# A change to a kernel

A Trainium2 kernel in raw Bass. Each change is traced through the code before it is run; then its result is given, and at the end why.

## The inputs

From the reference program:

~~~python
kernel_name = 'mk_macaron_d1_jaxref_r8_cc437e'
_drawn_inputs = setup_inputs
def setup_inputs(seed: int=0):
    np.random.seed(seed)
    _w = jnp.asarray
    def _L0_attn_setup():
        import jax, jax.numpy as jnp
        import numpy as np
        B, S, HID, NH, BS = (1, 256, 128, 16, 64)
        D = HID // NH
        THRESH = 0.01
        SCALE = D ** (-0.5)
        key = jax.random.key(seed)
        ks = jax.random.split(key, 5)
        wscale = 1.0 / np.sqrt(HID)
        x = jax.random.normal(ks[0], (B, S, HID), dtype=jnp.float32)
        wq = jax.random.normal(ks[1], (HID, HID), dtype=jnp.float32) * wscale
        wk = jax.random.normal(ks[2], (HID, HID), dtype=jnp.float32) * wscale
        wv = jax.random.normal(ks[3], (HID, HID), dtype=jnp.float32) * wscale
        wo = jax.random.normal(ks[4], (HID, HID), dtype=jnp.float32) * wscale
        return {'x': x, 'wq': wq, 'wk': wk, 'wv': wv, 'wo': wo}
    _L0_attn_in = _L0_attn_setup()
    def _L0_ffn_setup():
        import jax, jax.numpy as jnp
        import numpy as np
        TOPK = 4
        key = jax.random.key(seed)
        ks = jax.random.split(key, 9)
        B, T, D = (4, 256, 128)
        E, H = (32, 128)
        HS = H * TOPK
        s = lambda k, shape, fan: jax.random.normal(k, shape, dtype=jnp.float32) / np.sqrt(fan)
        return {'x': jax.random.normal(ks[0], (B, T, D), dtype=jnp.float32), 'router_w': s(ks[1], (E, D), D), 'router_bias': jnp.zeros((E,), dtype=jnp.float32), 'gate_w': s(ks[2], (E, H, D), D), 'up_w': s(ks[3], (E, H, D), D), 'down_w': s(ks[4], (E, D, H), H), 'sgate_w': s(ks[5], (HS, D), D), 'sup_w': s(ks[6], (HS, D), D), 'sdown_w': s(ks[7], (D, HS), HS)}
    _L0_ffn_in = _L0_ffn_setup()
    _d = {'L0_attn_x': _L0_attn_in['x'], 'L0_attn_wq': _L0_attn_in['wq'], 'L0_attn_wk': _L0_attn_in['wk'], 'L0_attn_wv': _L0_attn_in['wv'], 'L0_attn_wo': _L0_attn_in['wo'], 'L0_ffn_router_w': _L0_ffn_in['router_w'], 'L0_ffn_router_bias': _L0_ffn_in['router_bias'], 'L0_ffn_gate_w': _L0_ffn_in['gate_w'], 'L0_ffn_up_w': _L0_ffn_in['up_w'], 'L0_ffn_down_w': _L0_ffn_in['down_w'], 'L0_ffn_sgate_w': _L0_ffn_in['sgate_w'], 'L0_ffn_sup_w': _L0_ffn_in['sup_w'], 'L0_ffn_sdown_w': _L0_ffn_in['sdown_w']}
    _x0 = _d['L0_attn_x']
    _d['L0_attn_x'] = jax.random.normal(jax.random.fold_in(jax.random.key(seed), 1), (8, 512, 128), dtype=_x0.dtype)
    del _x0
    return _d
def setup_inputs(seed=0):
    import zlib
    import numpy as np
    out = dict(_drawn_inputs(seed))
    spreads = {'L0_ffn_router_bias': (0.0, 0.1)}
    factors = {}
    for name, (base, spread) in spreads.items():
        noise = np.random.default_rng([zlib.crc32(name.encode()), seed]).standard_normal(out[name].shape)
        drawn = base * np.exp(spread * noise) if base else spread * noise
        out[name] = jnp.asarray(drawn.astype(out[name].dtype))
    for name, factor in factors.items():
        out[name] = (out[name] * factor).astype(out[name].dtype)
    return out
~~~

## The kernel

This version passes the check below. Parts that the changes do not touch are left out, as marked.

~~~python
import concourse.bass as bass
from concourse import mybir
from contextlib import ExitStack
FP32 = mybir.dt.float32
BF16 = mybir.dt.bfloat16
U32 = mybir.dt.uint32
I32 = mybir.dt.int32
ALU = mybir.AluOpType
ACT = mybir.ActivationFunctionType
AX = mybir.AxisListType.X
P = 128
D = 128
NH, HD = 16, 8
# ... lines 14 to 18 left out
E, K, H, HS = 32, 4, 128, 512
# ... lines 20 to 23 left out
        self.engine, self.sem, self.n, self.off = engine, sem, 0, 0
# ... lines 25 to 41 left out
def build(nc, x, wqkv, wo, rw, rb, wgu, wd, sg, su, sd, out):
    T = x.shape[0]
    NB = T // 4
    CH = 2
    CT = T // CH
    TG = CT // 4
    BLK = (CT * P * K + E * (P - 1)) // P
# ... lines 49 to 51 left out
    with ctx:
        def sb(name, shape, dt=FP32):
            return ctx.enter_context(nc.sbuf_tensor(name, shape, dt))
        def sem(name):
            return ctx.enter_context(nc.semaphore(name))
# ... lines 57 to 61 left out
        X = sb("X", [P, T, D])
# ... lines 63 to 71 left out
        identf = sb("identf", [P, P])
# ... lines 73 to 85 left out
        arena_g = sb("arena_g", [P, CT * K * D])
        arena_n = sb("arena_n", [P, T * D])
        arena_o = sb("arena_o", [P, 2 * NH * 4 * 72])
        HC = CT // 2
        G0 = arena_g[:, :].rearrange("p (t k d) -> p t k d", t=CT, k=K)
        G1 = [m[:, 0:HC * K * D].rearrange("p (t k d) -> p t k d", t=HC, k=K) for m in (wd_s, arena_o)]
# ... lines 92 to 96 left out
        XNT = arena_n
        XN = arena_o[:, 0:T * D].rearrange("p (t d) -> p t d", t=T)
# ... lines 99 to 108 left out
        beside_xn = Carve(arena_o, T * D)
# ... lines 110 to 122 left out
        OH = beside_xn.take(K * E * CT // 2, BF16).rearrange("p (k e t) -> p k e t", k=K, e=E)
        OHP = work_g.take(K * E * CT).rearrange("p (k e t) -> p k e t", k=K, e=E)
# ... lines 125 to 127 left out
        topw = sb("topw", [P, CT, K])
        zsum = sb("zsum", [P, CT])
        wsum = sb("wsum", [P, CT])
        GW = [sb(f"GW{c}", [P, CT, K]) for c in range(CH)]
        posf = sb("posf", [P, K, CT])
        pack = sb("pack", [P, GR])
        pos = [sb(f"pos{c}", [P, K, CT], U32) for c in range(CH)]
# ... lines 135 to 154 left out
        qk_hi, qk_mid, qk_lo = ([in_g.take(256, BF16) for n in range(2)] for _ in range(3))
# ... lines 156 to 161 left out
        MN0, MN1, MX0, AL0, MX1, AL1, tmp = (in_n.take(512).rearrange("p (i h j) -> p i h j", i=4, h=NH) for _ in range(7))
# ... lines 163 to 181 left out
        def bank(n):
            return banks[:, n, :]
        s_x = [sem(f"s_x{c}") for c in range(CH)]
        s_w = sem("s_w")
        s_we = sem("s_we")
        s_zero = sem("s_zero")
        s_cst = sem("s_cst")
# ... lines 189 to 194 left out
        f_xn = sem("f_xn")
        f_tx = sem("f_tx")
        f_xnt = sem("f_xnt")
        f_log = sem("f_log")
# ... lines 199 to 205 left out
        f_pos = sem("f_pos")
        h_g = sem("h_g")
        h_s = sem("h_s")
        h_m = sem("h_m")
        h_y = sem("h_y")
        h_x = sem("h_x")
        e_scat = [sem(f"e_scat{c}") for c in range(CH)]
        e_xg = [sem(f"e_xg{s}") for s in range(2)]
        e_tx = sem("e_tx")
        e_xt = sem("e_xt")
        e_gu = sem("e_gu")
        e_s = sem("e_s")
        e_h = sem("e_h")
        e_th = sem("e_th")
        e_ht = sem("e_ht")
# ... lines 221 to 227 stand in the diff
        a_stat = sem("a_stat")
        a_sqrt = sem("a_sqrt")
        a_xa = sem("a_xa")
        a_tx = sem("a_tx")
        a_xt = sem("a_xt")
        a_qk = sem("a_qk")
        a_hi = sem("a_hi")
        a_rest = sem("a_rest")
        a_sum = sem("a_sum")
        a_parts = sem("a_parts")
        a_nat = sem("a_nat")
        a_natc = sem("a_natc")
        a_sd = sem("a_sd")
        a_kmd = sem("a_kmd")
        a_mb = sem("a_mb")
# ... lines 243 to 261 left out
        a_oc = sem("a_oc")
# ... lines 263 to 266 left out
        t_kr = sem("t_kr")
        t_w = sem("t_w")
        t_ao = sem("t_ao")
        t_at = sem("t_at")
        t_atc = sem("t_atc")
        t_op = sem("t_op")
        t_x = sem("t_x")
        s_out = sem("s_out")
        STK = 26 * 16
        AH = 4
        def steps():
            yield None, 0, [(-2, "P"), (-1, "AP"), (0, "BAP")]
            yield 2, 1, [(1, "TBAP"), (2, "TBAP")]
            yield None, 0, [(5, "TBAP"), (6, "TBA"), (7, "TB")]
# ... lines 281 to 286 stand in the diff
            for c in range(CH):
                sp.dma_start(X[:, c * CT:(c + 1) * CT, :], x[c * CT:(c + 1) * CT].rearrange("t p d -> p t d")).then_inc(s_x[c], 16)
            for dst, src in ((rw_s, rw), (rb_s, rb.rearrange("(a e) -> a e", a=1).to_broadcast([P, E])),
                             (sg_s, sg), (su_s, su), (wqkv_s, wqkv), (wo_s, wo)):
                sp.dma_start(dst[:, :], src).then_inc(s_w, 16)
            sp.dma_start(sd_s[:, :, :], sd).then_inc(s_w, 16)
            sp.wait_ge(s_zt, 1)
            for c in range(CH):
                for n in range(BLK // 16):
                    sp.dma_start(XS[c][n * 16 * P:(n + 1) * 16 * P, :].rearrange("(b p) d -> p b d", p=P),
                                 zero_t.rearrange("p (b d) -> p b d", d=D)).then_inc(s_zero, 16)
            sp.dma_start(wgu_s[:, :], wgu).then_inc(s_we, 16)
            sp.dma_start(wd_s[:, :], wd).then_inc(s_we, 16)
            def load_group(c, q, g, s):
                src = XS[c][bass.ds(g * 512, 512), :].rearrange("(b p) d -> p b d", p=P)
                sp.dma_start(XG[s][:, :, :], src).then_inc(e_xg[s], 16)
            def store_group(c, q, g, s):
                sp.wait_ge(e_yc, q * GR + g + 1)
                dst = YS[c][bass.ds(g * 512, 512), :].rearrange("(b p) d -> p b d", p=P)
                sp.dma_start(dst, YG[s][:, :, :]).then_inc(e_st[s], 16)
            def ffn(f):
                for c in range(CH):
                    q = CH * f + c
                    sp.wait_ge(e_scat[c], (f + 1) * CT * K * 16)
                    for s in range(2):
                        if q:
                            sp.wait_ge(e_tx, q * GR)
                        load_group(c, q, s, s)
                    def reload(i, s):
                        sp.wait_ge(e_tx, q * GR + 2 * i + s + 1)
# ... lines 317 to 320 left out
                    with sp.Fori(2, GR // 2 - 1) as i:
# ... lines 322 to 327 left out
            sp.wait_ge(e_yc, CH * GR)
            for s in range(2):
                for par in range(2):
                    dst = KS[s][64 * par + 48:64 * par + 56, :].rearrange("p (a n) -> p a n", n=512)
                    sp.dma_start(dst, key_block[:, :].unsqueeze(1).to_broadcast([8, 8, 512])).then_inc(a_cdma, 16)
                    dst = KS[s][64 * par + 56:64 * par + 59, :].rearrange("p (a n) -> p a n", n=512)
                    sp.dma_start(dst, ones_b[0:3, :].unsqueeze(1).to_broadcast([3, 8, 512])).then_inc(a_cdma, 16)
            def step(b, what):
                c, a = b.plus(2), b.plus(1)
                if "P" in what:
                    sp.wait_ge(a_parts, 2 * (c.index + 1))
                    for n in range(2):
                        for m, part in enumerate((qk_hi[n], qk_mid[n], qk_lo[n])):
                            sp.dma_start(qk_parts[c.slot][3 * n + m], part[:, :]).then_inc(a_dw, 16)
                if "A" in what:
                    sp.wait_ge(a_mtc, a.index + 1)
                    sp.dma_start(max_rows[a.slot], mrows[:, :]).then_inc(a_mw, 16)
                    sp.wait_ge(a_mw, 16 * (a.index + 1))
                    for par in range(2):
                        src = max_rows[a.slot].rearrange("(m h) n -> m h n", m=3)[:, par::2, :]
                        dst = QS[a.slot][64 * par + 56:64 * par + 59, :].rearrange("p (a n) -> p a n", n=512)
                        sp.dma_start(dst, src).then_inc(a_mr[a.slot], 16)
                if "P" in what:
                    sp.wait_ge(a_mbt, c.index + 1)
                    sp.dma_start(mask_rows[c.slot], mbt[:, :]).then_inc(a_dw, 16)
                    sp.wait_ge(a_dw, 7 * 16 * (c.index + 1))
                    if "B" in what:
                        sp.wait_ge(a_pv, NH * (b.index + 1))
                    for n, (stack, terms) in enumerate(((QS, (0, 0, 0, 1, 1, 2)), (KS, (0, 1, 2, 0, 1, 0)))):
                        for par in range(2):
                            for row, m in enumerate(terms):
# ... lines 359 to 361 left out
                                sp.dma_start(dst, src).then_inc(a_stk[c.slot], 16)
                    for par in range(2):
                        src = mask_rows[c.slot].rearrange("(h j) n -> j h n", j=8)[:, par::2, :]
                        dst = QS[c.slot][64 * par + 48:64 * par + 56, :].rearrange("p (a n) -> p a n", n=512)
                        sp.dma_start(dst, src).then_inc(a_stk[c.slot], 16)
            for rounds, _, part in steps():
                if rounds is None:
                    for k, what in part:
                        step(Batch(k), what)
                else:
                    with sp.Fori(0, rounds) as i:
                        for k, what in part:
                            step(Batch(k, i), what)
            sp.wait_ge(a_pv, NH * NB)
# ... lines 376 to 386 stand in the diff
            g = nc.gpsimd
            g.memset(zero_t, 0.0).then_inc(s_zt, 1)
            g.memset(eps_c[:, :], EPS)
            g.memset(ones_b[:, :], 1.0)
            g.memset(ones_f[:, :], 1.0)
            g.memset(identf[:, :], 0.0)
            g.memset(identb[:, :], 0.0)
            g.memset(block_diag[:, :, :], 0.0)
            g.memset(diag_sel[:, :, :], 0.0)
            g.memset(reset_e[:, :], 1.0)
            g.memset(pack[:, :], 0.0)
            ch.link(g.iota(iota_e[:, :], pattern=[[1, E]], base=0, channel_multiplier=0,
                           allow_small_or_imprecise_dtypes=True))
            g.iota(iota_p[:, :], pattern=[[0, 1]], base=0, channel_multiplier=1, allow_small_or_imprecise_dtypes=True)
# ... lines 401 to 407 left out
            for m in (identf, identb):
# ... lines 409 to 430 left out
            g.tensor_scalar(diag_bias[:, :, :], diag_sel[:, :, :], -1.0, BIG, ALU.add, ALU.mult).then_inc(s_cst, 1)
            def scatter(f, c):
# ... lines 433 to 435 left out
                    pool.wait_ge(s_zero, 16 * CH * (BLK // 16))
                if f:
                    pool.wait_ge(e_tx, CH * GR)
                for t in range(CT):
                    for k in range(K):
                        pool.indirect_dma_start(
                            XS[c], bass.IndirectOffsetOnAxis(ap=pos[c][:, k, t:t + 1], axis=0),
                            XN[:, c * CT + t, :], None).then_inc(e_scat[c], 16)
            def gather(f, c, tiles=range(CT)):
                q = CH * f + c
                if 0 in tiles:
                    for s in range(2):
                        pool.wait_ge(e_st[s], 16 * (q + 1) * (GR // 2))
                for t in tiles:
# ... lines 450 to 456 stand in the diff
            gather(0, 1, range(0, 4))
            pool.wait_ge(e_comb, CT)
            for s in range(2):
                last = g.memset(VA[s], 0.0)
            ch.link(last)
            for s in range(2):
                for half in range(2):
                    o = VA[s][:, :, :, 9 * half + 8:9 * half + 9].rearrange("p i h c -> p (i h) c")
                    last = g.tensor_scalar(o, ones_f[:, 0:4 * NH].unsqueeze(2), half_sel[:, half:half + 1], None, ALU.mult)
            ch.link(last)
            def values(b):
                pool.wait_ge(a_natc, 4 * (b.index + 1))
                pool.nop(nofuse=True)
                for i in range(4):
# ... lines 471 to 488 left out
            def step(b, what):
                a, c, t = b.plus(1), b.plus(2), b.plus(-1)
                if "T" in what:
                    weigh(t)
                if "A" in what:
                    if "T" in what:
# ... lines 495 to 503 left out
            for rounds, _, part in steps():
                if rounds is None:
                    for k, what in part:
                        step(Batch(k), what)
                else:
                    with pool.Fori(0, rounds) as i:
                        ch.enter(i, per)
                        for k, what in part:
                            step(Batch(k, i), what)
                        ch.leave(rounds)
            weigh(Batch(NB - 1))
            for c in range(CH):
                scatter(1, c)
            for c in range(CH):
                gather(1, c)
        @block.scalar
        def _(act):
# ... lines 521 to 535 stand in the diff
                        n = 4 * (CH * TG * f + g) + j
                        m = 4 * (g - c * TG) + j
                        act.wait_ge(h_g, n + 1)
                        if n >= 2:
                            act.wait_ge(h_m, n - 1)
# ... lines 541 to 546 stand in the diff
            def experts(f, c):
                q = CH * f + c
                def xt(g, s):
                    act.wait_ge(e_tx, q * GR + g + 1)
                    copy(XT[s][:, :], bank(4)).then_inc(e_xt, 1)
                def silu(g, s):
                    act.wait_ge(e_gu, q * GR + g + 1)
                    v = banks[:, 2 * s:2 * s + 2, :].rearrange("p a (b c) -> p (a b) c", c=256)
                    o = SG[s][:, :].rearrange("p (b c) -> p b c", b=4)
                    nc.scalar.activation(o, v[:, :, 0:128], ACT.Silu).then_inc(e_s, 1)
                def y(g, s):
                    act.wait_ge(e_y, q * GR + g + 1)
                    yg = YG[s][:, :, :].rearrange("p b d -> p (b d)")
                    copy(yg, bank(6 + s)).then_inc(e_yc, 1)
                def store_buffer(i, s):
# ... lines 562 to 581 left out
            def tail_copy(t, b0):
                act.wait_ge(t_at, t.index + 1)
                copy(AOT[:, :], b0).then_inc(t_atc, 1)
# ... lines 585 to 591 left out
            def take_ot(b, h, n):
# ... lines 593 to 595 left out
                copy(OT, bank(5)).then_inc(a_otc, 1)
            def take_o(b, h, n):
                act.wait_ge(a_ot, n + h + 1)
                o = O[b.slot][:, h, :, :, :].rearrange("p i (j a) c -> p (i j) (a c)", a=2)
                copy(o, bank(4).rearrange("p (m c) -> p m c", c=32)[:, :, 0:18]).then_inc(a_oc, 1)
            def step(b, what):
                a, c, t = b.plus(1), b.plus(2), b.plus(-1)
                n = NH * b.index
                if b.k == 0:
                    act.wait_ge(e_comb, CH * CT)
                for h in range(NH + 2):
                    if "B" in what:
                        if h >= 2:
                            take_ot(b, h - 2, n)
                        if h < NH:
                            probs(b, h, n)
                        if h >= 2:
                            take_o(b, h - 2, n)
                    if h == 0 and "P" in what:
                        act.wait_ge(a_stat, c.index + 1)
                        nc.scalar.activation(rstd[:, 0:4], mv[:, 0:4, 1], ACT.Sqrt, bias=eps_c[:, :]).then_inc(a_sqrt, 1)
                    if h == 8 and "P" in what:
                        act.wait_ge(a_tx, c.index + 1)
# ... lines 619 to 624 stand in the diff
                            if m == 0 and c.k >= 1:
                                act.wait_ge(a_dw, 7 * 16 * c.index)
                            copy(qk_hi[m][:, :], bank(m)).then_inc(a_hi, 1)
                    if h == 14 and "A" in what:
                        act.wait_ge(a_mt, a.index + 1)
                        nc.scalar.activation(mrows[:, :], bank(6).bitcast(BF16)[0:3 * NH, 0:512], ACT.Copy).then_inc(a_mtc, 1)
                        act.wait_ge(a_pd, a.index + 1)
                        mx = MX[a.slot].rearrange("p i h j -> p (i h j)")
                        nc.scalar.activation(mx, mx, ACT.Exp, scale=SCALE)
                        e = ediag[a.slot][:, :, :]
                        nc.scalar.activation(e, e, ACT.Exp, scale=SCALE).then_inc(a_pe, 1)
                    if h in (15, 16) and "P" in what:
                        for i in (2 * h - 30, 2 * h - 29):
                            act.wait_ge(a_nat, 4 * c.index + i + 1)
                            if i == 0 and c.k >= 1:
                                act.wait_ge(a_va, c.index)
                            nat = NAT[:, i, :, :, :].rearrange("p a h d -> p (a h d)")
                            copy(nat, bank(i % 2)[:, 0:384]).then_inc(a_natc, 1)
                    if h == 17 and "P" in what:
# ... lines 644 to 651 stand in the diff
            for rounds, _, part in steps():
                if rounds is None:
                    for k, what in part:
                        step(Batch(k), what)
                else:
                    with act.Fori(0, rounds) as i:
# ... lines 658 to 664 stand in the diff
        @block.vector
        def _(dve):
            v = nc.vector
            ch = Chain(dve, dch)
            def normalise(f, c):
                q = CH * f + c
                if f == 0:
                    dve.wait_ge(s_x[c], 16)
                    if c == 0:
                        dve.wait_ge(s_cst, 1)
                        dve.wait_ge(s_w, 7 * 16)
                for t in range(CT):
                    last = v.bn_stats(stats[:, t, :], X[:, c * CT + t, :])
                ch.link(last)
# ... lines 679 to 684 stand in the diff
                    for t in range(4 * n, 4 * n + 4):
# ... lines 686 to 691 stand in the diff
            def route(f, c):
                q = CH * f + c
                for t in range(CT):
                    last = v.max(top8[:, t, :], L[:, t, :])
                ch.link(last)
                yield
                for t in range(CT):
                    last = v.max_index(idx8[:, t, :], top8[:, t, :], L[:, t, :])
                ch.link(last)
                ch.link(v.tensor_copy(idxf[:, :, :], idx8[:, :, :]))
                yield
                v.tensor_tensor(L, L, top8[:, :, 0:1].to_broadcast([P, CT, E]), ALU.subtract).then_inc(f_lm, 1)
                v.tensor_tensor(OH[:, :, :, :],
                                iota_e[:, :].unsqueeze(1).unsqueeze(3).to_broadcast([P, K, E, CT]),
                                idxf[:, :, 0:K].rearrange("p t k -> p k t").unsqueeze(2).to_broadcast([P, K, E, CT]),
                                ALU.is_equal).then_inc(f_oh, 1)
                yield
# ... lines 709 to 713 left out
                yield
                for k in range(K):
                    last = v.tensor_tensor(OHP[:, k, :, :], OH[:, k, :, :], EX.rearrange("p t e -> p e t"), ALU.mult)
                ch.link(last)
                yield
# ... lines 719 to 723 left out
                ch.link(v.tensor_tensor(topw[:, :, :], topw[:, :, :],
                                        wsum[:, :].unsqueeze(2).to_broadcast([P, CT, K]), ALU.mult))
                ch.link(v.tensor_scalar(GW[c][:, :, :], topw[:, :, :], 0.5, None, ALU.mult))
                yield
# ... lines 728 to 739 left out
                yield
                v.tensor_tensor(place, bank(5), scan, ALU.add).then_inc(dch, 1)
                ch.n += 1
                dve.wait_ge(dch, ch.n)
                ch.link(v.tensor_tensor(place, place, tot, ALU.subtract))
                pl3 = place.rearrange("p (e t) -> p e t", e=E)
                ch.link(v.tensor_tensor(pl3, pl3, begin[:, :].unsqueeze(2).to_broadcast([P, E, CT]), ALU.add))
                for k in range(K):
                    last = v.tensor_tensor(OHP[:, k, :, :], OH[:, k, :, :], pl3, ALU.mult)
                ch.link(last)
                yield
                ch.link(v.tensor_reduce(posf[:, :, :], OHP[:, :, :, :].rearrange("p k e t -> p k t e"), AX, ALU.add))
                v.tensor_copy(pos[c][:, :, :], posf[:, :, :]).then_inc(f_pos, 1)
                yield
                dve.wait_ge(f_ebt, q + 1)
                v.tensor_copy(ids[c][:, :], bank(4)[0:1, 0:GR]).then_inc(f_ids, 1)
                yield
# ... lines 757 to 762 stand in the diff
                    dve.wait_ge(h_y, base + g + 1)
                    xg = X[:, 4 * g:4 * g + 4, :].rearrange("p t d -> p (t d)")
                    v.scalar_tensor_tensor(xg, bank(6), 0.5, xg, ALU.mult, ALU.add).then_inc(h_x, 1)
                for g in range(c * TG, (c + 1) * TG):
                    for j in range(4):
                        n = 4 * (base + g) + j
                        m = 4 * (g - c * TG) + j
                        dve.wait_ge(h_s, n + 1)
                        if j == 0 and g >= 2:
                            dve.wait_ge(h_y, base + g - 1)
                        v.tensor_tensor(SHT[g % 2][:, j, :], SH[j % 2][:, :], bank(2 + j % 2), ALU.mult).then_inc(h_m, 1)
                        if f == 1 and c == 0:
                            if m == LAST_TAIL["t1"]:
                                tail1(t)
                            if m == LAST_TAIL["t2"]:
                                tail2(t, bank(7))
                            if m == LAST_TAIL["t3"]:
                                tail3(t, bank(5))
                            for i in range(4):
                                if m == LAST_TAIL["t4"][i]:
                                    tail4(t, i)
                            if m == LAST_TAIL["t5"]:
                                tail5(t, bank(5))
# ... lines 786 to 791 stand in the diff
            def experts(f, c):
                q = CH * f + c
                def mul(g, s):
                    dve.wait_ge(e_s, q * GR + g + 1)
                    u = banks[:, 2 * s:2 * s + 2, :].rearrange("p a (b c) -> p (a b) c", c=256)
                    v.tensor_tensor(HG[s][:, :, :], SG[s][:, :].rearrange("p (b c) -> p b c", b=4), u[:, :, 128:256],
                                    ALU.mult).then_inc(e_h, 1)
                def ht(g, s):
                    dve.wait_ge(e_th, q * GR + g + 1)
                    v.tensor_copy(HT[s][:, :], bank(5)).then_inc(e_ht, 1)
                mul(0, 0)
                mul(1, 1)
                ht(0, 0)
                with dve.Fori(1, GR // 2) as i:
                    ht(2 * i - 1, 1)
                    mul(2 * i, 0)
                    ht(2 * i, 0)
                    mul(2 * i + 1, 1)
# ... lines 810 to 817 stand in the diff
                            last = v.scalar_tensor_tensor(xt, G[c][t][:, k, :], GW[c][:, t, k:k + 1], xt, ALU.mult, ALU.add)
                            if k == K - 1:
                                last.then_inc(e_comb, 1)
                        if k < K - 1:
                            ch.link(last)
            BJ = [P, 4, NH, 8]
            def tail1(t):
                o, s = O[t.slot], t.slot
                dve.wait_ge(a_oc, NH * (t.index + 1))
                dve.wait_ge(a_pe, t.index + 1)
                v.tensor_reduce(lsum[:, :, :], o[:, :, :, :, 8].rearrange("p h i j -> p i h j"), AX, ALU.add)
                ch.link(v.scalar_tensor_tensor(dcor[:, :, :], adiag[s][:, :, :], 1.0, ediag[s][:, :, :],
                                               ALU.subtract, ALU.mult))
                ch.link(v.tensor_tensor(lsum[:, :, :], lsum[:, :, :], dcor[:, :, :], ALU.subtract))
# ... lines 832 to 861 left out
            def tail5(t, b1):
                dve.wait_ge(t_op, t.index + 1)
                xg = X[:, bass.ds(4 * t.index, 4), :].rearrange("p t d -> p (t d)")
# ... lines 865 to 890 left out
            def normalise_rows(c):
                for j in range(4):
                    last = v.bn_stats(stats[:, j, :], X[:, bass.ds(4 * c.index + j, 1), :].rearrange("p a d -> p (a d)"))
# ... lines 894 to 900 left out
                for j in range(4):
                    last = v.tensor_scalar(xa[:, j, :], X[:, bass.ds(4 * c.index + j, 1), :].rearrange("p a d -> p (a d)"),
# ... lines 903 to 929 left out
            def step(b, what):
                a, c, t = b.plus(1), b.plus(2), b.plus(-1)
                if "T" in what:
                    tail1(t)
                if "P" in what:
                    normalise_rows(c)
                if "T" in what:
                    tail2(t, bank(6))
                    tail3(t, bank(7))
                for h in range(NH):
                    if "A" in what:
                        maxima(a, h)
                    if "T" in what:
                        if h in (3, 5, 7, 9):
# ... lines 944 to 955 stand in the diff
            combine(0, 0)
            dve.wait_ge(e_comb, CT)
            per = 2 * PER_DVE
            for rounds, _, part in steps():
                if rounds is None:
                    for k, what in part:
                        if k == 0:
                            combine(0, 1)
                            dve.wait_ge(e_comb, CH * CT)
                        step(Batch(k), what)
                else:
                    with dve.Fori(0, rounds) as i:
                        ch.enter(i, per)
                        for k, what in part:
# ... lines 970 to 976 stand in the diff
            combine(1, 0)
            combine(1, 1)
        @block.tensor
        def _(pe):
# ... lines 981 to 1006 stand in the diff
                    t = 4 * n + j
# ... lines 1008 to 1013 stand in the diff
                if c:
                    pe.wait_ge(f_pos, q)
                    pe.wait_ge(f_ids, q)
                for k in range(K):
                    mm(bank(5), tri[:, :], OH[:, k, :, :].rearrange("p e t -> p (e t)"), start=k == 0, stop=k == K - 1)
                for k in range(K):
                    last = mm(bank(4), ones_b[:, 0:P], OH[:, k, :, :].rearrange("p e t -> p (e t)"),
                              start=k == 0, stop=k == K - 1)
                last.then_inc(f_cnt, 1)
            def block_experts(f, c):
                pe.wait_ge(f_eb, CH * f + c + 1)
                mm(bank(4)[0:1, 0:GR], eblk[:, :], pack[:, :], start=True, stop=True).then_inc(f_ebt, 1)
            def shared(f, c):
                base = CH * TG * f
                t = Batch(NB - 1)
                def gate_up(g, j):
                    n = 4 * (base + g) + j
                    xn = XNT[:, g * 512:(g + 1) * 512]
                    if n >= 2:
                        pe.wait_ge(h_m, n - 1)
                    mm(bank(j % 2), sg_s[:, j * P:(j + 1) * P], xn, start=True, stop=True)
                    mm(bank(2 + j % 2), su_s[:, j * P:(j + 1) * P], xn, start=True, stop=True).then_inc(h_g, 1)
                    m = 4 * (g - c * TG) + j
                    if f == 1 and c == 0:
                        if m == LAST_TAIL["p"]:
                            pe.wait_ge(t_x, NB - 1)
                            tail_p(t, bank(7))
                        if m == LAST_TAIL["k"]:
                            tail_k(t, bank(5))
                        if m == LAST_TAIL["a"]:
# ... lines 1044 to 1049 stand in the diff
                        block_experts(f, c)
                def down(g):
                    pe.wait_ge(h_m, 4 * (base + g + 1))
                    if base + g:
                        pe.wait_ge(h_x, base + g)
                    for t in range(4):
                        for j in range(4):
                            last = mm(bank(6)[:, t * P:(t + 1) * P], SHT[g % 2][:, j, t * P:(t + 1) * P],
                                      sd_s[:, j, :], start=j == 0, stop=j == 3)
                    last.then_inc(h_y, 1)
                for g in range(c * TG, (c + 1) * TG):
                    gate_up(g, 0)
                    gate_up(g, 1)
                    if g > c * TG:
                        down(g - 1)
                    gate_up(g, 2)
                    gate_up(g, 3)
                down((c + 1) * TG - 1)
            def experts(f, c):
# ... lines 1069 to 1072 left out
                if c == 0:
                    pe.wait_ge(h_x, CH * TG * (f + 1))
                def first(g):
                    return q == 0 and isinstance(g, int) and g == 0
                def rows(g, i, s):
# ... lines 1078 to 1080 left out
                    for j in range(4):
                        last = tr(bank(4)[:, j * P:(j + 1) * P], XG[s][:, j, :], identf[:, :])
                    last.then_inc(e_tx, 1)
                def gate_up(g, s, four):
                    pe.wait_ge(e_xt, q * GR + g + 1)
                    for j in range(4):
                        o = bank(2 * s + j // 2)[:, 256 * (j % 2):256 * (j % 2) + 256]
                        which = (four >> (5 * j)) & (E - 1)
                        last = mm(o, XT[s][:, j * P:(j + 1) * P], wgu_s[:, bass.ds(which * (2 * H), 2 * H)],
                                  start=True, stop=True)
                    last.then_inc(e_gu, 1)
                def turn(g, s):
# ... lines 1093 to 1095 left out
                    for j in range(4):
                        last = tr(bank(5)[:, j * P:(j + 1) * P], HG[s][:, j, :], identf[:, :])
                    last.then_inc(e_th, 1)
                def down(g, s, four):
# ... lines 1100 to 1102 left out
                    for j in range(4):
                        which = (four >> (5 * j)) & (E - 1)
                        last = mm(bank(6 + s)[:, j * P:(j + 1) * P], HT[s][:, j * P:(j + 1) * P],
                                  wd_s[:, bass.ds(which * D, D)], start=True, stop=True)
                    last.then_inc(e_y, 1)
                def fetch(i):
                    for s in range(2):
                        if not isinstance(i, int) or i >= 1:
                            pe.reg_mov(packed_before[s], packed[s])
                        pe.reg_load(packed[s], ids[c][0:1, bass.ds(2 * i + s, 1)])
                def pair(i, first_pair=False, last_pair=False):
# ... lines 1114 to 1119 left out
                    if not first_pair:
                        turn(2 * i - 1, 1)
# ... lines 1122 to 1126 left out
                    turn(2 * i, 0)
# ... lines 1128 to 1140 left out
                turn(GR - 1, 1)
                down(GR - 2, 0, four[0])
                down(GR - 1, 1, four[1])
            def tail_p(t, b0):
                pe.wait_ge(t_pm, t.index + 1)
                for i in range(4):
                    m = MX[t.slot][:, i, :, :].rearrange("p h j -> p (h j)")
                    last = tr(b0[:, i * P:(i + 1) * P], m, identf[:, :])
# ... lines 1149 to 1154 left out
            def tail_a(t, b0):
                pe.wait_ge(t_ao, t.index + 1)
                for i in range(4):
                    o = AO[:, i, :, :].rearrange("p h d -> p (h d)")
                    last = tr(b0[:, i * P:(i + 1) * P], o, identf[:, :])
# ... lines 1160 to 1189 left out
            def turn_sums(b, h):
                pe.wait_ge(a_otc, NH * b.index + h + 1)
                if b.k >= 1 or h >= 1:
                    pe.wait_ge(a_oc, NH * b.index + h)
                for i in range(4):
                    last = tr(bank(4)[:, i * P:(i + 1) * P], OT[:, i * P:(i + 1) * P], identf[:, :])
                last.then_inc(a_ot, 1)
            def max_turn(a):
                pe.wait_ge(a_mp, a.index + 1)
                pe.nop(nofuse=True)
                for i in range(4):
                    m = mparts[:, i, :, :].rearrange("p m h -> p (m h)")
                    last = tr(bank(6).bitcast(BF16)[0:3 * NH, i * P:(i + 1) * P], m, identb[:, :])
                last.then_inc(a_mt, 1)
            def turn_rows(c, t):
# ... lines 1205 to 1207 left out
                for j in range(4):
                    last = tr(bank(7)[:, j * P:(j + 1) * P], xa[:, j, :], identf[:, :])
# ... lines 1210 to 1232 left out
            def step(b, what):
# ... lines 1234 to 1237 left out
                for h in range(NH + 2):
# ... lines 1239 to 1255 left out
                    if "T" in what:
# ... lines 1257 to 1261 left out
                            tail_a(t, bank(6))
                        if h == 11:
                            tail_o(t, bank(7))
                    if "P" in what:
                        if h == 8:
                            turn_rows(c, t if "T" in what else None)
                        if h == 13:
                            project(c, a if "A" in what else None)
                        if h in (15, 16):
                            project_rows(c, 2 * h - 30)
                            project_rows(c, 2 * h - 29)
                        if h == 16:
                            block_scores(c)
                        if h == 17:
# ... lines 1276 to 1283 stand in the diff
            pe.wait_ge(e_yc, CH * GR)
            for rounds, _, part in steps():
                if rounds is None:
                    for k, what in part:
                        step(Batch(k), what)
                else:
# ... lines 1290 to 1297 stand in the diff
PER_DVE = 22
def kernel(**inputs):
    import numpy as np
    import concourse.bacc as bacc
    from concourse.bass_utils import run_bass_kernel_spmd
    def lay(a):
        return np.ascontiguousarray(a)
    g = {k.replace("L0_", ""): np.asarray(v) for k, v in inputs.items()}
    arrays = {
        "x": lay(g["attn_x"].reshape(-1, P, D)),
        "wqkv": lay(np.concatenate([g["attn_wq"].T, g["attn_wk"].T, g["attn_wv"].T], axis=1)),
        "wo": lay(g["attn_wo"].T),
        "rw": lay(g["ffn_router_w"].T),
        "rb": lay(g["ffn_router_bias"]),
        "wgu": lay(np.concatenate([g["ffn_gate_w"].transpose(2, 0, 1), g["ffn_up_w"].transpose(2, 0, 1)],
                                  axis=2).reshape(D, E * 2 * H)),
        "wd": lay(g["ffn_down_w"].transpose(2, 0, 1).reshape(H, E * D)),
        "sg": lay(g["ffn_sgate_w"].T),
        "su": lay(g["ffn_sup_w"].T),
        "sd": lay(g["ffn_sdown_w"].T.reshape(4, P, D).transpose(1, 0, 2)),
# ... lines 1318 to 1325 left out
~~~

## The check

Each version is built for the chip and then run in the instruction-level simulator with its race detector on. The run must end, and the outputs must be finite and agree with the reference within bounds. A version can fail by a data race, a semaphore race, a deadlock, NaN or inf, wrong values, a read of memory that it has not written, or a refusal by the build. The simulator fills memory that was never written with NaN and refuses most reads of bytes that still belong to an earlier tile. The race detector takes semaphore waits and drains, with what follows from them, as order. Queue order serves between TensorE's matmuls and transposes, except in the row-tile case below; on another engine it does not order a compute instruction's write after an earlier compute instruction's read, whatever the distance. It also counts as data races, when nothing orders them, two engines on one PSUM bank and 32-partition quadrant, reads included; two matmuls from different row tiles of one tiling mode into one bank and quadrant; and two Pool instructions in which different Q7 cores both read or both write the same 16 partitions, the cores being counted from each operand's start partition. A wait on an engine's compute instruction covers its earlier compute instructions. Most reads of SBUF or PSUM bytes last written under another tensor's name are refused, padding included.

## Change 1, to the kernel above

~~~diff
--- before.py
+++ after.py
@@ -221,7 +221,7 @@
         e_y = sem("e_y")
         e_yc = sem("e_yc")
         e_st = [sem(f"e_st{s}") for s in range(2)]
-        e_gat = [sem(f"e_gat{c}") for c in range(CH)]
+        e_gat = [[sem(f"e_gat{c}_{n}") for n in range(TG)] for c in range(CH)]
         e_comb = sem("e_comb")
         a_va = sem("a_va")
         a_cdma = sem("a_cdma")
@@ -281,6 +281,7 @@
         LAST_TAIL = {"t1": 0, "p": 1, "t2": 1, "k": 2, "t3": 2, "t4": (3, 4, 4, 5), "a": 6, "o": 7, "t5": 8}
         def piece_slot(f, c, k):
             return 9 + k // 2 if f == 1 and c == 0 else k
+        READY = {"stat": 11, "sqrt": 12, "xn": 12, "turn": (12, 13, 14, 15)}
         block = ctx.enter_context(nc.Block())
         @block.sync
         def _(sp):
@@ -376,11 +377,10 @@
             sp.dma_start(wgu_s[:, :], wgu).then_inc(s_we, 16)
             sp.dma_start(wd_s[:, :], wd).then_inc(s_we, 16)
             ffn(1)
-            for c in range(CH):
-                sp.wait_ge(e_comb, (CH + c + 1) * CT)
-                sp.dma_start(out[c * CT:(c + 1) * CT].rearrange("t p d -> p t d"),
-                             X[:, c * CT:(c + 1) * CT, :]).then_inc(s_out, 16)
-            sp.wait_ge(s_out, 16 * CH)
+            for t in range(0, T, 4):
+                sp.wait_ge(e_comb, CH * CT + t + 4)
+                sp.dma_start(out[t:t + 4].rearrange("t p d -> p t d"), X[:, t:t + 4, :]).then_inc(s_out, 16)
+            sp.wait_ge(s_out, 16 * (T // 4))
         @block.gpsimd
         def _(pool):
             ch = Chain(pool, pch)
@@ -450,7 +450,7 @@
                     for k in range(K):
                         pool.indirect_dma_start(
                             G[c][t][:, k, :], None, YS[c],
-                            bass.IndirectOffsetOnAxis(ap=pos[c][:, k, t:t + 1], axis=0)).then_inc(e_gat[c], 16)
+                            bass.IndirectOffsetOnAxis(ap=pos[c][:, k, t:t + 1], axis=0)).then_inc(e_gat[c][t // 4], 16)
             scatter(0, 0)
             scatter(0, 1)
             gather(0, 0)
@@ -521,15 +521,15 @@
             ch = Chain(act, ach)
             def copy(dst, src):
                 return nc.scalar.activation(dst, src, ACT.Copy)
-            def normalise(f, c):
+            def root(f, c):
                 q = CH * f + c
                 act.wait_ge(f_stat, q + 1)
                 if q == 0:
                     act.wait_ge(s_cst, 1)
                 nc.scalar.activation(rstd[:, :], mv[:, :, 1], ACT.Sqrt, bias=eps_c[:, :]).then_inc(f_sqrt, 1)
-                for n in range(TG):
-                    act.wait_ge(f_tx, q * TG + n + 1)
-                    copy(XNT[:, (c * TG + n) * 512:(c * TG + n + 1) * 512], bank(4 + n % 2)).then_inc(f_xnt, 1)
+            def take_rows(f, c, n, b):
+                act.wait_ge(f_tx, (CH * f + c) * TG + n + 1)
+                copy(XNT[:, (c * TG + n) * 512:(c * TG + n + 1) * 512], b).then_inc(f_xnt, 1)
             def shared(f, c):
                 for g in range(c * TG, (c + 1) * TG):
                     for j in range(4):
@@ -541,6 +541,11 @@
                         nc.scalar.activation(SH[j % 2][:, :], bank(j % 2), ACT.Silu).then_inc(h_s, 1)
                         if f == 1 and c == 0 and m == LAST_TAIL["a"]:
                             tail_copy(Batch(NB - 1), bank(7))
+                        if c == 0 and m == READY["sqrt"]:
+                            root(f, 1)
+                        for n in range(TG):
+                            if c == 0 and m == READY["turn"][n]:
+                                take_rows(f, 1, n, bank(4 + n % 2))
                         if m == piece_slot(f, c, 3):
                             act.wait_ge(f_lm, CH * f + c + 1)
                             nc.scalar.activation(EX, L, ACT.Exp).then_inc(f_ex, 1)
@@ -619,6 +624,11 @@
                         copy(xaT[:, :], bank(7)).then_inc(a_xt, 1)
                     if h == 10 and "T" in what:
                         tail_copy(t, bank(6))
+                    if b.k == NB - 1:
+                        if h == 11:
+                            root(1, 0)
+                        if 12 <= h < 12 + TG:
+                            take_rows(1, 0, h - 12, bank(h % 2))
                     if h == 13 and "P" in what:
                         for m in range(2):
                             act.wait_ge(a_qk, 2 * c.index + m + 1)
@@ -644,8 +654,10 @@
                         act.wait_ge(a_mn, c.index + 1)
                         mn = MN[c.slot].rearrange("p i h j -> p (i h j)")
                         copy(mn, bank(1)).then_inc(a_mnc, 1)
+            root(0, 0)
+            for n in range(TG):
+                take_rows(0, 0, n, bank(4 + n % 2))
             for c in range(CH):
-                normalise(0, c)
                 shared(0, c)
             experts(0, 0)
             experts(0, 1)
@@ -658,7 +670,6 @@
                         for k, what in part:
                             step(Batch(k, i), what)
             for c in range(CH):
-                normalise(1, c)
                 shared(1, c)
             experts(1, 0)
             experts(1, 1)
@@ -679,6 +690,7 @@
                 for t in range(CT):
                     last = v.bn_aggr(mv[:, t, :], stats[:, t, :])
                 last.then_inc(f_stat, 1)
+                yield
                 dve.wait_ge(f_sqrt, q + 1)
                 ch.link(v.reciprocal(rstd[:, :], rstd[:, :]))
                 for n in range(TG):
@@ -686,6 +698,9 @@
                         last = v.tensor_scalar(XN[:, c * CT + t, :], X[:, c * CT + t, :], mv[:, t, 0:1],
                                                rstd[:, t:t + 1], ALU.subtract, ALU.mult)
                     last.then_inc(f_xn, 1)
+                    yield
+            def take_logits(f, c):
+                q = CH * f + c
                 dve.wait_ge(f_log, q + 1)
                 ch.link(v.tensor_tensor(L, bank(6 + c).rearrange("p (t e) -> p t e", t=CT),
                                         rb_s[:, :].unsqueeze(1).to_broadcast([P, CT, E]), ALU.add))
@@ -757,6 +772,7 @@
             def shared(f, c):
                 base = CH * TG * f
                 pieces = route(f, c)
+                ready = normalise(f, 1)
                 done = 0
                 t = Batch(NB - 1)
                 def finish(g):
@@ -786,6 +802,11 @@
                         while done < PIECES and piece_slot(f, c, done) == m:
                             next(pieces)
                             done += 1
+                        if c == 0 and m == READY["stat"]:
+                            next(ready)
+                        for i in range(TG):
+                            if c == 0 and m == READY["turn"][i]:
+                                next(ready)
                     if g > c * TG:
                         finish(g - 1)
                 finish((c + 1) * TG - 1)
@@ -810,8 +831,8 @@
                 ht(GR - 1, 1)
             def combine(f, c):
                 q = CH * f + c
-                dve.wait_ge(e_gat[c], (f + 1) * CT * K * 16)
                 for t0 in range(0, CT, 4):
+                    dve.wait_ge(e_gat[c][t0 // 4], (f + 1) * 4 * K * 16)
                     for k in range(K):
                         for t in range(t0, t0 + 4):
                             xt = X[:, c * CT + t, :]
@@ -944,12 +965,17 @@
                             tail4(t, (h - 3) // 2)
                 if "T" in what:
                     tail5(t, bank(7))
+                if b.k == NB - 1:
+                    for _ in normalise(1, 0):
+                        pass
                 if "A" in what:
                     rows(a)
                 if "P" in what:
                     prepare(c)
+            for _ in normalise(0, 0):
+                pass
             for c in range(CH):
-                normalise(0, c)
+                take_logits(0, c)
                 shared(0, c)
             experts(0, 0)
             experts(0, 1)
@@ -970,7 +996,7 @@
                             step(Batch(k, i), what)
                         ch.leave(rounds)
             for c in range(CH):
-                normalise(1, c)
+                take_logits(1, c)
                 shared(1, c)
             experts(1, 0)
             experts(1, 1)
@@ -981,26 +1007,17 @@
             mm, tr = nc.tensor.matmul, nc.tensor.transpose
             packed = [pe.alloc_register(f"packed{s}") for s in range(2)]
             packed_before = [pe.alloc_register(f"packed_before{s}") for s in range(2)]
-            def normalise(f, c):
+            def turn_xn(f, c, n, b):
                 q = CH * f + c
-                if q == 0:
-                    pe.wait_ge(s_cst, 1)
-                    pe.wait_ge(s_w, 7 * 16)
-                if f == 1 and c == 0:
-                    pe.wait_ge(a_oc, NH * NB)
-                if c:
+                pe.wait_ge(f_xn, q * TG + n + 1)
+                if c and n == 0:
                     pe.wait_ge(f_pos, q)
                     pe.wait_ge(f_ids, q)
-                for n in range(TG):
-                    pe.wait_ge(f_xn, q * TG + n + 1)
-                    if n >= 2 or c:
-                        pe.wait_ge(f_xnt, q * TG + n - 1)
-                    for j in range(4):
-                        last = tr(bank(4 + n % 2)[:, j * P:(j + 1) * P], XN[:, c * CT + 4 * n + j, :], identf[:, :])
-                    last.then_inc(f_tx, 1)
-                    if n >= 1:
-                        logits(q, c, n - 1)
-                logits(q, c, TG - 1).then_inc(f_log, 1)
+                if n >= 2:
+                    pe.wait_ge(f_xnt, q * TG + n - 1)
+                for j in range(4):
+                    last = tr(b[:, j * P:(j + 1) * P], XN[:, c * CT + 4 * n + j, :], identf[:, :])
+                last.then_inc(f_tx, 1)
             def logits(q, c, n):
                 pe.wait_ge(f_xnt, q * TG + n + 1)
                 for j in range(4):
@@ -1008,6 +1025,10 @@
                     last = mm(bank(6 + c)[:, t * E:(t + 1) * E], XNT[:, (c * CT + t) * P:(c * CT + t + 1) * P],
                               rw_s[:, :], start=True, stop=True)
                 return last
+            def all_logits(f, c):
+                for n in range(TG):
+                    last = logits(CH * f + c, c, n)
+                last.then_inc(f_log, 1)
             def counts(f, c):
                 q = CH * f + c
                 pe.wait_ge(f_oh, q + 1)
@@ -1044,6 +1065,9 @@
                             tail_a(t, bank(7))
                         if m == LAST_TAIL["o"]:
                             tail_o(t, bank(5))
+                    for n in range(TG):
+                        if c == 0 and m == READY["turn"][n]:
+                            turn_xn(f, 1, n, bank(4 + n % 2))
                     if m == piece_slot(f, c, 4):
                         counts(f, c)
                     if m == piece_slot(f, c, 8):
@@ -1276,8 +1300,14 @@
                             turn_mask(c)
                     if h == 14 and "A" in what:
                         max_turn(a)
+                    if b.k == NB - 1 and 12 <= h < 12 + TG:
+                        turn_xn(1, 0, h - 12, bank(h % 2))
+            pe.wait_ge(s_cst, 1)
+            pe.wait_ge(s_w, 7 * 16)
+            for n in range(TG):
+                turn_xn(0, 0, n, bank(4 + n % 2))
             for c in range(CH):
-                normalise(0, c)
+                all_logits(0, c)
                 shared(0, c)
             experts(0, 0)
             experts(0, 1)
@@ -1290,8 +1320,9 @@
                     with pe.Fori(0, rounds) as i:
                         for k, what in part:
                             step(Batch(k, i), what)
+            pe.wait_ge(a_oc, NH * NB)
             for c in range(CH):
-                normalise(1, c)
+                all_logits(1, c)
                 shared(1, c)
             experts(1, 0)
             experts(1, 1)
~~~

### Trace

**1. Hunks in order, with no judgement.**
- `e_gat` becomes 2 x TG semaphores, one per chunk and group of four tiles.
- `READY` is added: stat 11, sqrt 12, turn (12, 13, 14, 15).
- sync: the output store is cut into pieces of four tiles, waiting on `e_comb` and counting `s_out`.
- gpsimd: each gather increments `e_gat[c][t // 4]`.
- scalar: `normalise` is split into `root` (reads mv, writes rstd) and `take_rows` (bank to XNT). Both are called inside `shared(f, 0)` for chunk 1, and inside step 7 for chunk (1, 0).
- vector: `normalise` becomes a generator, and `take_logits` is split off. The generator is advanced in `shared` and in step 7. `combine` waits per group.
- tensor: `normalise` is split into `turn_xn` and `all_logits`. `turn_xn` runs in `gate_up` on banks 4/5 and in step 7 on banks 0/1. The waits on `s_cst`, `s_w` and `a_oc` move.

**2. Sizes.** x is 8*512 = 4096 rows of 128, so T = 32, NB = 8, CT = 16, TG = 4. Within a chunk m runs 0..15. q = 2f + c.

**3. Gather and combine counts.** Tile t of chunk c gives K = 4 gathers of 16 each, so a group of four tiles adds 256 per f. `dve.wait_ge(e_gat[c][t0 // 4], (f + 1) * 4 * K * 16)` asks for 256 and then 512, the full total each time. The Trainium skill says that only the full DMA count means that all data has landed. The f = 1 gathers are issued after the f = 1 `e_st` wait, so no partial count can satisfy the wait. The gathers in `range(0, 4)` all fall in group 0. This agrees.

**4. Output.** After f = 0 `e_comb` stands at 32. `e_comb >= 32 + t + 4` means tiles 0..t+3 of f = 1. `combine` finishes its groups in that order, and each k = 3 instruction increments once. `s_out` reaches 16*8, which is what the last wait asks. Closed.

**5. Generator trips.** `ready = normalise(f, 1)` yields once after `f_stat` and once after each of four `f_xn`, five in all. It is advanced at m = 11 (stat) and at m = 12, 13, 14, 15 (turn), also five times. No StopIteration arises.

**6. Step 7: do XN and XNT overwrite live data?** XN chunk 0 is arena_o floats 0..2047. The arena is two slots of 4608 floats, and batch 7 has slot 1. The new DVE block follows `tail5(t, bank(7))`, whose `t_op` wait follows batch 6's tails. XNT chunk 0 covers 0..2047 of arena_n, which is MN0, MN1, MX0 and AL0. Batch 7's MX1 and AL1 lie at 2048 and above, if `in_n` starts at 0; that line is left out. Slot-0 readers are finished before `f_stat`. The printed users of banks 0 and 1 are under "P", absent from `(7, "TB")`; the bank of batch scores is left out. Nothing fails on the printed lines.

**7. Step 7: can it stall?** ACT stops in `root(1, 0)` at h = 11 for `f_stat`. DVE needs `tail5`, hence PE's `tail_o` at h = 11. ACT has by then done `probs` for h = 11 and the copies before it. PE waits on `f_xn` only at h = 12, after `tail_o`. No cycle is visible.

**8. Is X ready for normalise(1, 1)?** Batch 7's `tail5` writes X[28..31] on DVE after the multiply of m = 8. At m = 11 DVE has waited on `h_s` for m = 11. ACT reached that through `act.wait_ge(h_m, n - 1)`, so the multiply of m = 9 is complete, and it covers `tail5`. The read of fresh X is ordered. mv and rstd are free too: DVE waited on `f_log`, which follows `f_xn` of chunk 0 through `f_tx` and `f_xnt`.

**9. f = 0, chunk 0: `turn_xn(0, 1, n, ...)` at m = 12.** q = 1, so `pe.wait_ge(f_pos, q)` and `pe.wait_ge(f_ids, q)` ask for 1. `piece_slot(0, 0, k)` is k. PE issues `block_experts` at m = 8. By the printed yields of `route`, DVE's pos piece is k = 8 and its ids piece is k = 9. Both are past before m = 12, and banks 4 and 5 are no longer read by the route. The first pass goes through.

**10. f = 1, chunk 0: the same call with the other slot table.** `piece_slot(1, 0, k)` is `9 + k // 2`. Counts (k = 4) fall at m = 11, and `block_experts` (k = 8) at m = 13. `READY["turn"][0]` is 12.

PE at m = 12 issues its gate and up matmuls, then calls `turn_xn(1, 1, 0, bank(4))` with q = 3:
- `pe.wait_ge(f_xn, 13)`;
- since c = 1 and n = 0, `pe.wait_ge(f_pos, 3)` and `pe.wait_ge(f_ids, 3)`.

Who raises `f_ids` to 3? Each route increments it once. Routes q = 0 and 1 give 2, and the third comes from `route(1, 0)`, q = 2. That piece begins `dve.wait_ge(f_ebt, q + 1)`, so it needs `f_ebt` = 3. `f_ebt` is incremented only by `block_experts`. Its q = 2 call stands in PE's stream at m = 13, after the wait at m = 12.

**11. Could another path supply it?** The cycle is: PE at m = 12 waits for `f_ids` = 3; DVE waits for `f_ebt` = 3; `block_experts(1, 0)` is behind PE's wait. PE's sequencer takes its stream in program order, and the matmuls are never reordered. Even an unseen yield in the elided parts of `route` could not help, because the ids copy follows the `f_ebt` wait whatever its slot. In the old code the same two waits stood in `normalise(1, 1)`, after all of `shared(1, 0)`, hence after `block_experts`.

A second cycle sits at m = 13. PE's turn for n = 1 precedes `block_experts` in `gate_up`, while DVE runs pieces 8 and 9 before the `next(ready)` that gives `f_xn` = 14. The first cycle is met before it.

**12. Remaining places.** At m = 12, bank 4 is rewritten only after `f_xn` = 13, and DVE gives that after its pieces 6 and 7 have read banks 4 and 5. There is no bank conflict there. The moved `a_oc` wait precedes `all_logits(1, 0)`. The six added semaphores cannot be totalled from the printed lines.

**13. Weighing.** No race shows in the printed lines before the f = 1 shared expert. The wait on `f_ids >= 3` at m = 12 depends on an instruction behind it in the same PE stream, on every schedule and for all data. The forecast is a hang in the second half, with PE, DVE and then every other engine stopped.

Verdict before the run: it deadlocks (chance of passing: 3 in 100).

### Result

The version deadlocked.

~~~text
DeadlockException: Deadlock detected!
simulate(): machine quiescent with 18 timeline(s) still parked — deadlock:
  core 0 I-11434: parked on SemWait { wait: SyncWait { sync_type: semaphore, id: 125, ant_name: Some("h_s"), wait_mode: sem_ge_imm, wait_value: Some(46), wait_reg: None }, receive_overhead_ns: 7 }
  core 0 I-1907: parked on SemWait { wait: SyncWait { sync_type: semaphore, id: 123, ant_name: Some("f_pos"), wait_mode: sem_ge_imm, wait_value: Some(3), wait_reg: None }, receive_overhead_ns: 8 }
  core 0 I-21999: parked on SemWait { wait: SyncWait { sync_type: semaphore, id: 123, ant_name: Some("f_pos"), wait_mode: sem_ge_imm, wait_value: Some(3), wait_reg: None }, receive_overhead_ns: 12 }
[cut]
~~~

## Trying a fix

Step 10 found it. PE parks at m = 12 on `pe.wait_ge(f_pos, q)` with q = 3, the value of two printed lines. `h_s` 46 is DVE's wait at n = 45, m = 13, ahead of pieces 8 and 9. The turns must follow m = 13.

~~~diff
--- before.py
+++ after.py
@@ -282,5 +282,5 @@
         def piece_slot(f, c, k):
             return 9 + k // 2 if f == 1 and c == 0 else k
-        READY = {"stat": 11, "sqrt": 12, "xn": 12, "turn": (12, 13, 14, 15)}
+        READY = {"stat": 11, "sqrt": 12, "xn": 12, "turn": (14, 14, 15, 15)}
         block = ctx.enter_context(nc.Block())
         @block.sync
~~~

`block_experts` and DVE's pieces now come at m = 13, before the first turn at m = 14, and bank 4 is free by `f_ids`. DVE runs each slot's pieces before `next(ready)`, which is still called five times. The turns in banks 4 and 5 keep their `f_xnt` waits, served by copies in the same order. The remaining risk is a hidden fault in the second half, or a left-out line. Chance of passing: 85 in 100.

The patched version passed the check.

The run confirms that turns at m = 14 and 15 end the hang; the patched version was not run on a chip. It cures the fault, giving up the overlap of turns with m = 12 and 13, also for f = 0. "The turns must follow m = 13" is too strong: they must follow `block_experts` in PE's stream. "DVE's pieces now come at m = 13" is false: only pieces 8 and 9 come there, as they did before the patch.

## Why change 1 failed

The circle closes through ACT. DVE's pos piece stands behind its wait for ACT's Silu of m = 13, which needs PE's matmuls of that slot, and these stand behind PE's own wait. ACT is held in `take_rows` as well.

The rule comes from the code: a wait must not precede, in its own stream, work that its producer needs. Before the change, `normalise(1, 1)` stood after all of `shared(1, 0)`, which protected both waits.

A chip would be harmed too: the circle needs no particular timing, and the Trainium skill's TensorE page keeps matmuls in program order.

The trace in hindsight. The place and the kind were right, but the reported semaphore was not the one chosen. Step 10 decided it by setting m = 12 against m = 13, then followed only `f_ids`.

Step 11 is false in "PE at m = 12 waits for `f_ids` = 3" and in "DVE waits for `f_ebt` = 3": PE parks one line earlier, and DVE parks before its pos piece, so neither of those waits is reached. The dependence that step 13 states for the `f_ids` wait is true, but it is not the wait that stops PE. The `f_ids` circle exists in the code but is masked; that it would hang alone is not run. The second circle of step 11, at m = 13, is absent from the patched version, whose turns start at 14.

The pass settles the doubts about `e_gat` and arenas for the simulator only. Step 6 rested on left-out lines for `in_n` and for the bank of the batch scores.

To carry over. When work is moved into a numbered slot of a loop shared by several engines, compare the slot of each wait it brings with the slot where the producer runs, for every slot table in use, here `piece_slot` with f = 1 and c = 0. Check every wait in the moved block in order, since the first unmet one is where the engine stops.
